# A change to a kernel

A Trainium2 kernel in raw Bass for eight cores. Each change is traced through the code before it is run; then its result is given, and at the end why.

## The inputs

From the reference program:

~~~python
kernel_name = 'mk_seq_postln_d1_jaxref_1024_7bf56a'
~~~

The reference program's inputs, by name, type and shape, before any split over the cores:

~~~text
L0_attn_h: float32 [8, 4096, 1024]
L0_attn_W_dkv: float32 [1024, 128]
L0_attn_b_dkv: float32 [128]
L0_attn_W_dq: float32 [1024, 128]
L0_attn_b_dq: float32 [128]
L0_attn_W_uk: float32 [128, 768]
L0_attn_b_uk: float32 [768]
L0_attn_W_uv: float32 [128, 1024]
L0_attn_b_uv: float32 [1024]
L0_attn_W_uq: float32 [128, 768]
L0_attn_b_uq: float32 [768]
L0_attn_W_qr: float32 [128, 256]
L0_attn_b_qr: float32 [256]
L0_attn_W_kr: float32 [1024, 256]
L0_attn_b_kr: float32 [256]
L0_attn_W_o: float32 [1024, 1024]
L0_attn_b_o: float32 [1024]
L0_ffn_kernel: float32 [1024, 1024]
L0_ffn_bias: float32 [1024]
L0_ffn_a: float32 [1024, 16]
L0_ffn_b: float32 [16, 1024]
~~~

## The kernel

This version passes the check below. Parts that the changes do not touch are left out, as marked.

~~~python
import numpy as np
import ml_dtypes
import concourse.bass as bass
import concourse.mybir as mybir
from concourse.bass_utils import run_bass_kernel_spmd
from contextlib import ExitStack
F32 = mybir.dt.float32
BF16 = mybir.dt.bfloat16
AF = mybir.ActivationFunctionType
ALU = mybir.AluOpType
AX = mybir.AxisListType
bfdt = ml_dtypes.bfloat16
D = 1024
H = 16
NP = H // 2
RANK = 16
MAGIC = 12582912.0
def _host_layout(inp, S):
# ... lines 19 to 54 left out
    cosT = np.zeros((128, S), f32)
    sinT = np.zeros((128, S), f32)
    for h in range(16):
        for j in range(8):
            r = 16 * j + h
            cosT[r] = cos4[:, j % 4]
            sinT[r] = (-sin4[:, j % 4]) if j < 4 else sin4[:, j % 4]
    bpad = np.zeros((128, 1024), f32)
    bpad[0:16] = np.asarray(inp["L0_ffn_b"], f32)
    return dict(
        Wq_cat=Wq_cat, bq_cat=bq_cat, Wk_cat=Wk_cat, bk_cat=bk_cat,
        Wqr_jm=Wqr_jm, bqr_jm=bqr_jm, Wkr_jm=Wkr_jm, bkr_jm=bkr_jm,
        cosT=cosT.astype(bfdt), sinT=sinT.astype(bfdt), bpad=bpad,
# ... lines 68 to 73 left out
        W_dkv=np.asarray(inp["L0_attn_W_dkv"], f32),
        W_dq=np.asarray(inp["L0_attn_W_dq"], f32),
        W_uv=np.asarray(inp["L0_attn_W_uv"], f32),
        W_o=np.asarray(inp["L0_attn_W_o"], f32),
        W_ffn=np.asarray(inp["L0_ffn_kernel"], f32),
        a_l=np.asarray(inp["L0_ffn_a"], f32),
# ... lines 80 to 86 stand in the diff
    "ld_wo0", "ld_wo1", "ld_wo2", "ld_wo3", "ld_wf0", "ld_wf1", "ld_wf2", "ld_wf3", "ld_wfk",
    "ld_x0", "ld_x1", "st_x0", "st_x1", "st_out0", "st_out1",
    "ld_xe0", "ld_xe1", "ld_xe2", "ld_xe3", "st_end",
    "init", "bias_in", "x1b_done", "bias_e",
    "mm_ckv", "mm_cq", "mm_kr", "mm_kn", "mm_v", "s_done", "pv_done", "mm_misc",
    "mm_oe", "tr_e", "mm_ze", "mm_fe",
    "ev_ckv", "ev_cq", "ev_kr", "ev_kn", "exp_done", "ln_rstd", "x1b_e", "x1t_e", "fin_e", "lnr_e",
    "rope_k", "ev_v", "rope_q", "ev_misc", "den_free", "rec_done", "nrm_done", "ln_dve",
    "wj_free", "wq1", "wqz", "wscl", "add_e", "bn_e", "mv_e", "x1_e", "z_e", "nb_e",
)
def build_program(S):
    NQT = S // 512
    NKC = S // 128
    NSP = S // 512
    NPAIR = NQT * NP
    NG = NPAIR * NKC
    TU = NP * NKC
    LAST = NQT - 1
    nc = bass.Bass("TRN2", target_bir_lowering=False)
    dr = {}
    def din(name, shape, dt=F32):
        dr[name] = nc.dram_tensor(name, list(shape), dt, kind="ExternalInput").ap()
    din("h", (S, D))
# ... lines 110 to 134 left out
    def scratch(name, shape, dt):
        return nc.dram_tensor(name, list(shape), dt, kind="Internal").ap()
    rotk_scr = scratch("rotk_scr", [256, S], BF16)
    rotq_scr = scratch("rotq_scr", [256, 1024], BF16)
    cq_scr = scratch("cq_scr", [128, S], BF16)
# ... lines 140 to 144 left out
    Ksb = sbt("Ksb", [128, NP * S], BF16)
    Vsb = sbt("Vsb", [128, NKC * 1024], BF16)
    Qsb = sbt("Qsb", [128, NP * 512], BF16)
# ... lines 148 to 152 left out
    wq_sb = sbt("wq_sb", [128, 1024], BF16)
    wqr_sb = sbt("wqr_sb", [128, 256], BF16)
    a_sb = sbt("a_sb", [128, 128], BF16)
    bpad_sb = sbt("bpad_sb", [128, 1024], BF16)
    bo_sb = sbt("bo_sb", [128, 1024], BF16)
    bf_sb = sbt("bf_sb", [128, 1024], BF16)
    ident_sb = sbt("ident_sb", [128, 128], BF16)
    ones_sb = sbt("ones_sb", [128, 32], BF16)
    cq_sb = sbt("cq_sb", [128, 512], BF16)
    cos_sb = sbt("cos_sb", [128, 512], BF16)
    sin_sb = sbt("sin_sb", [128, 512], BF16)
    qra = sbt("qra", [128, 512], BF16)
    qrs = sbt("qrs", [128, 512], BF16)
    qrc = sbt("qrc", [128, 512], BF16)
    rec = sbt("rec", [128, 256], F32)
    rbc = sbt("rbc", [128, 512], F32)
    zb_sb = sbt("zb_sb", [128, 128], BF16)
    bdkv_sb = sbt("bdkv_sb", [128, 1], F32)
    bdq_sb = sbt("bdq_sb", [128, 1], F32)
    bqc_sb = sbt("bqc_sb", [128, NP], F32)
    bkc_sb = sbt("bkc_sb", [128, NP], F32)
    bqr_sb = sbt("bqr_sb", [128, 2], F32)
    bkr_sb = sbt("bkr_sb", [128, 2], F32)
# ... lines 176 to 187 left out
    def bank(b):
        return PS[:, 512 * b:512 * (b + 1)]
# ... lines 190 to 203 left out
    hTb = (osb[:, 0:4096], osb[:, 4096:8192], wbuf[:, 0:4096], wbuf[:, 4096:8192])
    Xb = X.ap().bitcast(BF16)
    wdkv_sb, wdq_sb, wkr_sb = Xb[:, 0:1024], Xb[:, 1024:2048], Xb[:, 2048:4096]
    wk_sb, wuv_sb, buv_sb = Psb[:, 0:1024], Psb[:, 1024:2048], Psb[:, 2048:3072]
# ... lines 208 to 216 stand in the diff
    x1be = [Vsb[:, 1024 * i:1024 * (i + 1)] for i in range(4)]
# ... lines 218 to 223 stand in the diff
    for T in range(NQT):
        qt, nx = T - 1, T + 1
        tail, more = T > 0, nx < NQT
        seq = []
        if tail:
            seq.append((4, ("qp", T, 7)))
# ... lines 230 to 235 left out
        if more:
            for k in range(2):
                seq.append((106, ("qr", nx, k)))
            seq.append((112, ("qp", nx, 0)))
            seq.append((112, ("qp", nx, 1)))
        if tail:
            seq.append((114, ("tr", qt, 3)))
        if more:
            seq.append((112, ("qp", nx, 2)))
# ... lines 245 to 255 left out
        for lo, st in seq:
# ... lines 257 to 285 left out
    misc_no = {}
# ... lines 287 to 290 left out
    for p in range(NP):
        misc_no["qp", 0, p] = n_misc
        n_misc += 1
    for tm, _, st in events:
        g = int(tm) // 256 * TU + int((tm % 256) * TU / 256)
        bg_at.setdefault(min(g, NG - 1), []).append(st)
    for g in sorted(bg_at):
        for st in bg_at[g]:
            if st[0] in ("qr", "qp", "tr", "z") or (st[0], st[-1]) in (("o", 3), ("f", 4)):
                misc_no[st] = n_misc
                n_misc += 1
    def misc_of(st):
        last = {"o": 3, "f": 4}
        return misc_no[st[:4] + (last[st[0]],)] if st[0] in last else misc_no[st]
# ... lines 305 to 307 left out
    for P in range(NPAIR):
        for k, off in enumerate((1, 2, 3, 4, 5, 5, 5 + max(1, NKC // 4 - 1))):
            ep_at.setdefault(min((P + 1) * NKC + off, NG), []).append((P, k))
    with ExitStack() as ctx:
# ... lines 312 to 317 stand in the diff
        ld_wo = [sem["ld_wo%d" % c] for c in range(4)]
        ld_wf = [sem["ld_wf%d" % c] for c in range(4)]
# ... lines 320 to 324 left out
        def _(sp):
            for nm, dst in (("ident", ident_sb), ("bdkv", bdkv_sb), ("bdq", bdq_sb),
                            ("bq_cat", bqc_sb), ("bk_cat", bkc_sb),
# ... lines 328 to 349 stand in the diff
                                 ).then_inc(sem["ld_tabq"], 16)
                if st[0] == "rope":
                    sp.wait_ge(sem["ev_misc"], misc_no["qr", qt, 1] + 1)
                    sp.dma_start(out=rotq_scr[128:256, 512 * par:512 * (par + 1)],
                                 in_=qrc[:, :]).then_inc(sem["st_rqc"], 16)
                    sp.wait_ge(sem["rope_q"], 5 * qt + 5)
                    sp.dma_start(out=rotq_scr[0:128, 512 * par:512 * (par + 1)],
                                 in_=qra[:, :]).then_inc(sem["st_rqa"], 16)
                if st[0] == "qp":
                    p = st[2]
                    sp.wait_ge(sem["st_rqc"], 16 * (qt + 1))
                    sp.wait_ge(sem["st_rqa"], 16 * (qt + 1))
                    sp.wait_ge(sem["ev_misc"], misc_no[st] + 1)
                    for r0, hh in ((48, 2 * p), (112, 2 * p + 1)):
                        src = rotq_scr[:, 512 * par:512 * (par + 1)].rearrange(
                            "(b j s) c -> b j s c", b=2, j=8)[:, :, hh:hh + 1, :].rearrange(
# ... lines 366 to 389 stand in the diff
                        "(bj p two) c -> bj p two c", p=NP, two=2)[:, :, odd, :]
# ... lines 391 to 399 stand in the diff
                    if P:
                        sp.wait_ge(sem["nrm_done"], P)
                    for hh in range(2):
                        for q in range(2):
                            for r in range(2):
                                sp.dma_start(
                                    out=rbc[64 * hh + 32 * r:64 * hh + 32 * (r + 1),
                                            256 * q:256 * (q + 1)],
                                    in_=rec[64 * hh + 32 * q:64 * hh + 32 * (q + 1), :]
                                ).then_inc(sem["ld_rec"], 16)
            def tail_step(st):
                if st[0] == "xl":
# ... lines 412 to 420 left out
                    if ph == 1:
                        src = dr["h"][512 * qt + 128 * sub:512 * qt + 128 * (sub + 1), :]
                    else:
                        sp.wait_ge(st_x[sub % 2], 16 * (2 * qt + sub // 2 + 1))
                        src = x1_scr[128 * sub:128 * (sub + 1), :]
                    sp.dma_start(out=Xt(n), in_=src).then_inc(ld_x[n % 2], 16)
# ... lines 427 to 436 left out
                if st[0] == "wl":
# ... lines 438 to 442 left out
                    else:
                        sp.wait_ge(sem["mm_kr"], 2 * NSP)
                        sp.wait_ge(sem["mm_cq"], NSP)
# ... lines 446 to 458 left out
            for g in range(NG + 1):
# ... lines 460 to 473 left out
                if g == xe_at:
                    sp.wait_ge(sem["s_done"], xe_at)
                    for i in range(4):
                        sp.dma_start(out=XE[i], in_=dr["h"][512 * LAST + 128 * i:
# ... lines 478 to 485 left out
            sp.wait_ge(st_out[0], 16 * 2 * LAST)
            sp.wait_ge(st_out[1], 16 * 2 * LAST)
# ... lines 488 to 517 stand in the diff
            gp.memset(eps_sb[:, :], 1e-5).then_inc(sem["init"], 1)
            gp.memset(zb_sb[:, :], 0.0).then_inc(sem["init"], 1)
            gp.memset(ones_sb[:, :], 1.0).then_inc(sem["init"], 1)
            for s in range(2, NSP):
                load_h(s)
            gp.dma_start(out=a_sb[:, :].rearrange("p (c n) -> p c n", n=RANK),
                         in_=dr["a_l"].rearrange("(c p) n -> p c n", p=128)
                         ).then_inc(sem["ld_tail"], 16)
            gp.dma_start(out=bpad_sb[:, :], in_=dr["bpad"]).then_inc(sem["ld_tail"], 16)
            gp.wait_ge(sem["ld_krot"], 32 * NSP)
            for half in range(2):
                gp.dma_start(
                    out=wo_p[:, 4096 * half:4096 * (half + 1)].rearrange("p (j k) -> p j k", k=1024),
                    in_=dr["W_o"][512 * half:512 * (half + 1), :].rearrange("(j p) k -> p j k", p=128)
                ).then_inc(sem["st_wo"], 16)
            gp.wait_ge(sem["rope_k"], 5 * NSP)
            gp.dma_start(out=bo_sb[:, :], in_=dr["b_o"].partition_broadcast(128)
                         ).then_inc(sem["ld_tail"], 16)
            gp.dma_start(out=bf_sb[:, :], in_=dr["b_ffn"].partition_broadcast(128)
                         ).then_inc(sem["ld_tail"], 16)
            def tail_step(st):
                if st[0] == "xl":
# ... lines 540 to 544 left out
                    gp.tensor_tensor(Xt(n), Xt(n), (bo_sb if ph == 1 else bf_sb)[:, :], op=ALU.add
                                     ).then_inc(sem["bias_in"], 1)
                if st[0] == "la":
# ... lines 548 to 551 left out
                    gp.tensor_tensor(vare[:, :], mv[:, 1:2], eps_sb[:, 0:1], op=ALU.add
# ... lines 553 to 556 left out
                if st[0] == "ap" and st[2] == 1:
# ... lines 558 to 562 left out
                    elif sub:
                        gp.wait_ge(sem["mm_misc"], misc_no["tr", qt, sub - 1] + 1)
                    else:
                        gp.wait_ge(sem["mm_misc"], misc_no["tr", qt - 1, 3] + 1)
                    gp.tensor_copy(x1b[:, :], Xt(n)).then_inc(sem["x1b_done"], 1)
                if st[0] == "wo":
                    qt, c = st[1:]
                    if qt < 0:
                        gp.wait_ge(sem["st_wo"], 32)
                        gp.wait_ge(sem["mm_cq"], NSP)
                    else:
                        gp.wait_ge(sem["mm_misc"], misc_no["f", qt, 3, 1, 4] + 1)
                    gp.dma_start(out=wbuf[:, 2048 * c:2048 * (c + 1)],
                                 in_=wo_p[:, 2048 * c:2048 * (c + 1)]).then_inc(ld_wo[c], 16)
                if st[0] == "wf":
                    qt, c = st[1:]
                    gp.wait_ge(sem["st_wf"], 128)
                    gp.wait_ge(sem["mm_misc"], misc_no["o", qt, 3, 1, 3] + 1)
# ... lines 581 to 586 left out
            gp.memset(Vsb[:, 4096:4608], 0.0).then_inc(sem["init"], 1)
            for i in range(4):
                gp.wait_ge(ld_xe[i], 16)
                gp.wait_ge(sem["ld_tail"], 64)
                gp.tensor_tensor(XE[i], XE[i], bo_sb[:, :], op=ALU.add).then_inc(sem["bias_e"], 1)
            for i in range(4):
                gp.wait_ge(sem["x1_e"], i + 1)
                gp.tensor_tensor(XE[i], XE[i], bf_sb[:, :], op=ALU.add).then_inc(sem["bias_e"], 1)
        @block.tensor
# ... lines 596 to 669 stand in the diff
                    sub, half, c2 = st[2:]
                    if c2 == 0:
                        pe.wait_ge(sem["ev_misc"], misc_of(st))
                    for c in (2 * c2, 2 * c2 + 1):
                        if sub == 0 and half == 0:
                            pe.wait_ge(sem["nrm_done"], NP * qt + c + 1)
                            if c % 2 == 0:
                                pe.wait_ge(ld_wo[c2], 16 * (qt + 1))
                        m = pe.matmul(bank(7), osb_tok(qt, sub, c),
# ... lines 679 to 682 left out
                if st[0] == "tr":
                    sub = st[2]
                    pe.wait_ge(sem["ev_misc"], misc_no[st])
# ... lines 686 to 690 left out
                if st[0] == "z":
                    sub = st[2]
                    pe.wait_ge(sem["ev_misc"], misc_no[st])
# ... lines 694 to 699 left out
                if st[0] == "f":
                    sub, half, c2 = st[2:]
                    if c2 == 0:
                        pe.wait_ge(sem["ev_misc"], misc_of(st))
                    if sub == 0 and half == 0 and c2 < 4:
                        pe.wait_ge(ld_wf[c2], 16 * (qt + 1))
                    for c in range(2 * c2, min(8, 2 * c2 + 2)):
                        pe.matmul(bank(7), osb_tok(qt, sub, c),
                                  wbuf[:, 1024 * c + 512 * half:1024 * c + 512 * (half + 1)],
                                  start=(c == 0), stop=False)
                    if c2 == 4:
                        pe.matmul(bank(7), zb_sb[:, :], bpad_sb[:, 512 * half:512 * (half + 1)],
                                  start=False, stop=True).then_inc(sem["mm_misc"], 1)
            def scores(g):
                qt, p, kc = g // TU, (g // NKC) % NP, g % NKC
                b0 = 1024 * (g % 2)
                if g == 0:
# ... lines 717 to 725 stand in the diff
                    pe.wait_ge(ld_qr[p], 32 * (qt + 1))
                for hh in range(2):
                    rows = slice(64 * hh, 64 * (hh + 1))
                    k0 = S * p + 128 * kc
                    m = pe.matmul(PS[:, b0 + 512 * hh:b0 + 512 * (hh + 1)],
                                  Ksb[rows, k0:k0 + 128], Qsb[rows, 512 * p:512 * (p + 1)],
                                  tile_position=(64 * hh, 0))
                m.then_inc(sem["s_done"], 1)
            def values(g):
# ... lines 735 to 740 stand in the diff
                    pe.wait_ge(sem["exp_done"], u + 1)
                    p0 = 1024 * (u % 4)
                    for j in range(4):
                        v0 = 1024 * (u % NKC) + 128 * p + 32 * j
                        pe.matmul(PS[32 * j:32 * (j + 1), b0:b0 + 512], Vsb[:, v0:v0 + 32],
# ... lines 746 to 769 left out
            pe.wait_ge(sem["ev_misc"], n_misc)
            for i in range(4):
                for half in range(2):
                    for c in range(8):
                        if i == 0 and half == 0:
                            pe.wait_ge(sem["nrm_done"], NP * LAST + c + 1)
# ... lines 776 to 795 left out
            def ffn(i):
                if i == 0:
                    pe.wait_ge(sem["ld_wfk"], 64)
                for half in range(2):
                    if half:
                        pe.wait_ge(sem["z_e"], i + 1)
                    for c in range(8):
                        pe.matmul(bank(2 * i + half), osb_tok(LAST, i, c),
# ... lines 804 to 807 left out
                    pe.matmul(bank(2 * i + half), zbe[i], bpad_sb[:, 512 * half:512 * (half + 1)],
                              start=False, stop=True).then_inc(sem["mm_fe"], 1)
            for i in range(5):
                if i < 4:
                    turn(i)
                    lora(i)
                if i >= 1:
# ... lines 815 to 852 stand in the diff
            cell = [wjs[:, 32 * i:32 * (i + 1)] for i in range(4)]
            def inv_std(i, ph):
# ... lines 855 to 857 left out
                act.activation(cell[i][:, c0 + 14:c0 + 15], cell[i][:, c0 + 13:c0 + 14], AF.Ln,
                               bias=eps_sb[:, 0:1]).then_inc(sem["lnr_e"], 1)
# ... lines 860 to 862 left out
            for i in range(5):
                if i < 4:
                    inv_std(i, 0)
                    act.wait_ge(sem["nb_e"], i + 1)
                    act.activation(x1be[i], XE[i], AF.Identity, bias=cell[i][:, 14:15],
# ... lines 868 to 874 left out
            for i in range(4):
                inv_std(i, 1)
                act.wait_ge(sem["nb_e"], 4 + i + 1)
                for hf in range(2):
                    act.activation(XE[i][:, 512 * hf:512 * (hf + 1)],
                                   XE[i][:, 512 * hf:512 * (hf + 1)], AF.Identity,
                                   bias=cell[i][:, 30:31], scale=cell[i][:, 31:32]
# ... lines 882 to 893 stand in the diff
                qt = st[1]
                if st[0] == "qr":
                    blk = st[2]
                    dve.wait_ge(sem["mm_misc"], misc_no[st] + 1)
                    if qt:
# ... lines 899 to 940 stand in the diff
                    dve.wait_ge(sem["pv_done"], (P + 1) * NKC)
                    if P:
                        dve.wait_ge(sem["ld_rec"], 128 * P)
                    dve.tensor_copy(rec[:, :], PS[:, 3072:3328]).then_inc(sem["den_free"], 1)
                if 1 <= k <= 4:
# ... lines 946 to 948 left out
                    dve.reciprocal(rec[:, cols], rec[:, cols]).then_inc(sem["rec_done"], 1)
                if k == 6:
                    dve.wait_ge(sem["ld_rec"], 128 * (P + 1))
                    if qt >= 2 and p == 0:
                        dve.wait_ge(sem["mm_misc"], misc_no["f", qt - 2, 3, 1, 4] + 1)
                    dve.tensor_tensor(osb_pair(qt, p), bank(4 + P % 2), rbc[:, :], op=ALU.mult
# ... lines 955 to 961 left out
            def tail_step(st):
                if (st[0], st[-1]) in (("o", 3), ("f", 4)):
# ... lines 964 to 968 left out
                    dve.tensor_tensor(Xh(n, half), bank(7), Xh(n, half), op=ALU.add
                                      ).then_inc(sem["ev_misc"], 1)
                    dve.wait_ge(sem["ev_misc"], m + 1)
# ... lines 972 to 977 left out
                if st[0] == "tr":
                    qt, sub = st[1:]
                    dve.wait_ge(sem["mm_misc"], misc_no[st] + 1)
                    dve.tensor_copy(osb_sub(qt, sub),
                                    PSb[:, 7168:8192].rearrange("p (c t) -> p c t", t=128)
                                    ).then_inc(sem["ev_misc"], 1)
                if st[0] == "z":
                    qt, sub = st[1:]
                    dve.wait_ge(sem["mm_misc"], misc_no[st] + 1)
                    if qt == 0 and sub == 0:
                        dve.wait_ge(sem["init"], 4)
                    dve.tensor_copy(zb_sb[0:16, :], PS[0:16, 3584:3712]).then_inc(sem["ev_misc"], 1)
                if st[0] == "wj":
# ... lines 991 to 999 left out
                    if j >= 8:
                        dve.wait_ge(sem["wscl"], 4)
                        dve.tensor_scalar(Xt(j), Xt(j), scl[:, 2:3], MAGIC, op0=ALU.mult,
# ... lines 1003 to 1010 stand in the diff
                                          op1=ALU.mult).then_inc(sem["wqz"], 1)
                if st[0] == "ws":
# ... lines 1013 to 1020 left out
            for g in range(NG + 1):
                for P, k in ep_at.get(g, ()):
                    ep_step(P, k)
                for st in bg_at.get(g, ()):
                    if st[0] in ("qr", "qp", "rope"):
                        q_step(st)
# ... lines 1027 to 1083 left out
def kernel(**inputs):
    h_all = np.asarray(inputs["L0_attn_h"], np.float32)
    B, S, _ = h_all.shape
# ... lines 1087 to 1098 left out
~~~

## The check

Each version is built for the chip and then run in the instruction-level simulator with its race detector on. The run must end, and the outputs must be finite and agree with the reference within bounds. A version can fail by a data race, a semaphore race, a deadlock, NaN or inf, wrong values, a read of memory that it has not written, or a refusal by the build. The simulator fills memory that was never written with NaN and refuses most reads of bytes that still belong to an earlier tile.

## Change 1, to the kernel above

~~~diff
--- before.py
+++ after.py
@@ -80,7 +80,8 @@
     )
 SEMS = (
     "ld_small", "ld_buv", "ld_wdkv", "ld_wdq", "ld_wkr", "ld_wk", "ld_wuv", "ld_wq", "ld_tail",
-    "ld_ht0", "ld_ht1", "ld_ht2", "ld_ht3", "ld_tabk", "ld_tabq", "st_cq0", "st_cq1", "st_rk",
+    "ld_ht0", "ld_ht1", "ld_ht2", "ld_ht3", "ld_tabk0", "ld_tabk1", "ld_h0", "ld_tabq", "st_cq0", "st_cq1",
+    "st_rk0", "st_rk1",
     "ld_krot", "ld_cq", "st_rqa", "st_rqc",
     "ld_qr0", "ld_qr1", "ld_qr2", "ld_qr3", "ld_qr4", "ld_qr5", "ld_qr6", "ld_qr7",
     "ld_rec", "st_wo", "st_wf", "ld_wj0", "ld_wj1", "st_max", "ld_max",
@@ -208,9 +209,16 @@
     ckv_sb = (Psb[:, 3072:3584], Psb[:, 3584:4096])
     cqst = (x1b[:, 0:512], x1b[:, 512:1024])
     rbcb = rbc.ap().bitcast(BF16)
-    kra, krs = rbcb[:, 0:512], rbcb[:, 512:1024]
-    krc = rec.ap().bitcast(BF16)
-    kcos, ksin = bo_sb[:, 0:512], bf_sb[:, 0:512]
+    krs = rbcb[:, 512:1024]
+    v_last = 1024 * (NKC - 4)
+    kra = (Vsb[:, v_last:v_last + 512], rbcb[:, 0:512])
+    krc = (Vsb[:, v_last + 512:v_last + 1024], rec.ap().bitcast(BF16))
+    kcos = (bo_sb[:, 0:512], bo_sb[:, 512:1024])
+    ksin = (bf_sb[:, 0:512], bf_sb[:, 512:1024])
+    def ht_total(s):
+        return 32 * (s // 4 + 1) - (16 if s % 4 == 0 else 0)
+    def cq_stores(s):
+        return s // 2 if s % 2 == 0 else s // 2 + 1
     KsbF = Ksb.ap().bitcast(F32)
     wfk = Ksb[:, 0:8192]
     XE = [KsbF[:, 4096 + 1024 * i:4096 + 1024 * (i + 1)] for i in range(4)]
@@ -218,6 +226,8 @@
     zbe = [Vsb[:, 4096 + 128 * i:4096 + 128 * (i + 1)] for i in range(4)]
     wfk_at = LAST * TU + NKC * 8192 // S
     xe_at = LAST * TU + NKC * 16384 // S
+    q0_at = [(s, k) for s in range(1, NSP + 1) for k in ((0, 2) if NSP > 4 else (0, 2, 4))][:10]
+    q0_steps = [("qr", 0, 0), ("qr", 0, 1)] + [("qp", 0, p) for p in range(NP)]
     events = []
     def at(tile, t, st):
         events.append((tile * 256 + t, len(events), st))
@@ -312,6 +322,8 @@
         sem = {n: ctx.enter_context(nc.semaphore(n)) for n in SEMS}
         block = ctx.enter_context(nc.Block())
         ld_ht = [sem["ld_ht%d" % b] for b in range(4)]
+        st_rk = (sem["st_rk0"], sem["st_rk1"])
+        ld_tabk = (sem["ld_tabk0"], sem["ld_tabk1"])
         st_cq = (sem["st_cq0"], sem["st_cq1"])
         ld_qr = [sem["ld_qr%d" % p] for p in range(8)]
         ld_wj = (sem["ld_wj0"], sem["ld_wj1"])
@@ -328,22 +340,20 @@
                             ("bqr_jm", bqr_sb), ("bkr_jm", bkr_sb)):
                 sp.dma_start(out=dst[:, :], in_=dr[nm]).then_inc(sem["ld_small"], 16)
             def tables_k(s):
-                if s:
-                    sp.wait_ge(sem["rope_k"], 5 * s)
-                sp.dma_start(out=kcos, in_=dr["cosT"][:, 512 * s:512 * (s + 1)]
-                             ).then_inc(sem["ld_tabk"], 16)
-                sp.dma_start(out=ksin, in_=dr["sinT"][:, 512 * s:512 * (s + 1)]
-                             ).then_inc(sem["ld_tabk"], 16)
+                sp.dma_start(out=kcos[s % 2], in_=dr["cosT"][:, 512 * s:512 * (s + 1)]
+                             ).then_inc(ld_tabk[s % 2], 16)
+                sp.dma_start(out=ksin[s % 2], in_=dr["sinT"][:, 512 * s:512 * (s + 1)]
+                             ).then_inc(ld_tabk[s % 2], 16)
             def q_step(st):
                 qt, par = st[1], st[1] % 2
                 tau = 512 * qt
                 if st[0] == "ql":
-                    sp.wait_ge(st_cq[par], 16 * (qt // 2 + 1))
                     if qt:
+                        sp.wait_ge(st_cq[par], 16 * cq_stores(qt))
                         sp.wait_ge(sem["mm_misc"], misc_no["qp", qt - 1, 7] + 1)
                         sp.wait_ge(sem["rope_q"], 5 * qt)
-                    sp.dma_start(out=cq_sb[:, :], in_=cq_scr[:, tau:tau + 512]
-                                 ).then_inc(sem["ld_cq"], 16)
+                        sp.dma_start(out=cq_sb[:, :], in_=cq_scr[:, tau:tau + 512]
+                                     ).then_inc(sem["ld_cq"], 16)
                     sp.dma_start(out=cos_sb[:, :], in_=dr["cosT"][:, tau:tau + 512]
                                  ).then_inc(sem["ld_tabq"], 16)
                     sp.dma_start(out=sin_sb[:, :], in_=dr["sinT"][:, tau:tau + 512]
@@ -366,24 +376,9 @@
                             "b j s c -> (b j s) c")
                         sp.dma_start(out=Qsb[r0:r0 + 16, 512 * p:512 * (p + 1)], in_=src
                                      ).then_inc(ld_qr[p], 16)
-            Q0 = [("ql", 0), ("rope", 0)] + [("qp", 0, p) for p in range(NP)]
-            tables_k(0)
-            for s in range(NSP):
+            def rot_load(s):
                 tau = 512 * s
-                sp.wait_ge(sem["ev_kr"], 2 * s + 2)
-                sp.dma_start(out=rotk_scr[128:256, tau:tau + 512], in_=krc
-                             ).then_inc(sem["st_rk"], 16)
-                sp.wait_ge(sem["ev_cq"], s + 1)
-                sp.dma_start(out=cq_scr[:, tau:tau + 512], in_=cqst[s % 2]
-                             ).then_inc(st_cq[s % 2], 16)
-                sp.wait_ge(sem["rope_k"], 5 * s + 5)
-                sp.dma_start(out=rotk_scr[0:128, tau:tau + 512], in_=kra
-                             ).then_inc(sem["st_rk"], 16)
-                if s + 1 < NSP:
-                    tables_k(s + 1)
-                if s == 1:
-                    q_step(Q0[0])
-                sp.wait_ge(sem["st_rk"], 32 * (s + 1))
+                sp.wait_ge(st_rk[s % 2], 32 * (s // 2 + 1))
                 sp.wait_ge(sem["ev_kn"], 8 * (s + 1))
                 for r0, odd in ((48, 0), (112, 1)):
                     src = rotk_scr[:, tau:tau + 512].rearrange(
@@ -391,9 +386,35 @@
                     dst = Ksb[r0:r0 + 16, 0:NP * S].rearrange("r (p c) -> r p c", c=S)[
                         :, :, tau:tau + 512]
                     sp.dma_start(out=dst, in_=src).then_inc(sem["ld_krot"], 16)
+            tables_k(0)
+            tables_k(1)
+            for s in range(NSP):
+                tau = 512 * s
+                sp.wait_ge(sem["ev_kr"], 2 * s + 2)
+                sp.dma_start(out=rotk_scr[128:256, tau:tau + 512], in_=krc[s % 2]
+                             ).then_inc(st_rk[s % 2], 16)
+                sp.wait_ge(sem["rope_k"], 5 * s + 5)
+                sp.dma_start(out=rotk_scr[0:128, tau:tau + 512], in_=kra[s % 2]
+                             ).then_inc(st_rk[s % 2], 16)
+                if s + 2 < NSP:
+                    tables_k(s + 2)
+                if s:
+                    sp.wait_ge(sem["ev_cq"], s + 1)
+                    sp.dma_start(out=cq_scr[:, tau:tau + 512], in_=cqst[s % 2]
+                                 ).then_inc(st_cq[s % 2], 16)
+                    rot_load(s - 1)
+                if s == 0:
+                    q_step(("ql", 0))
                 if s == 2:
-                    for st in Q0[1:]:
-                        q_step(st)
+                    q_step(("rope", 0))
+                if s >= 3:
+                    for p in range(NP):
+                        if q0_at[2 + p][0] == s - 1 or (s == 3 and q0_at[2 + p][0] < s - 1):
+                            q_step(("qp", 0, p))
+            rot_load(NSP - 1)
+            for p in range(NP):
+                if q0_at[2 + p][0] >= NSP - 1:
+                    q_step(("qp", 0, p))
             def ep_step(P, k):
                 if k == 5:
                     sp.wait_ge(sem["rec_done"], 4 * (P + 1))
@@ -488,30 +509,31 @@
             sp.wait_ge(sem["st_end"], 16 * 8)
         @block.gpsimd
         def _(gp):
-            gp.dma_start(out=wdkv_sb, in_=dr["W_dkv"].rearrange("(c p) n -> p c n", p=128)
-                         ).then_inc(sem["ld_wdkv"], 16)
             def load_h(s):
                 b = s % 4
                 if s >= 4:
                     gp.wait_ge(sem["mm_cq"], s - 3)
                 if s >= 2:
-                    gp.wait_ge(ld_ht[(s - 2) % 4], 32 * ((s - 2) // 4 + 1))
+                    gp.wait_ge(ld_ht[(s - 2) % 4], ht_total(s - 2))
                 for k in range(2):
                     gp.dma_start(
                         out=hTb[b][:, 2048 * k:2048 * (k + 1)].rearrange("p (c t) -> p c t", t=512),
                         in_=dr["hT"][512 * k:512 * (k + 1), 512 * s:512 * (s + 1)].rearrange(
-                            "(c p) t -> p c t", p=128)).then_inc(ld_ht[b], 16)
+                            "(c p) t -> p c t", p=128)
+                    ).then_inc(sem["ld_h0"] if s == 0 and k == 0 else ld_ht[b], 16)
+            gp.dma_start(out=wdkv_sb, in_=dr["W_dkv"].rearrange("(c p) n -> p c n", p=128)
+                         ).then_inc(sem["ld_wdkv"], 16)
             load_h(0)
             gp.dma_start(out=wkr_sb.rearrange("p (c k) -> p c k", k=256),
                          in_=dr["Wkr_jm"].rearrange("(c p) k -> p c k", p=128)
                          ).then_inc(sem["ld_wkr"], 16)
             gp.dma_start(out=wdq_sb, in_=dr["W_dq"].rearrange("(c p) n -> p c n", p=128)
                          ).then_inc(sem["ld_wdq"], 16)
+            load_h(1)
             gp.dma_start(out=wk_sb, in_=dr["Wk_cat"]).then_inc(sem["ld_wk"], 16)
             gp.dma_start(out=wuv_sb, in_=dr["W_uv"]).then_inc(sem["ld_wuv"], 16)
             gp.dma_start(out=buv_sb, in_=dr["b_uv"].partition_broadcast(128)
                          ).then_inc(sem["ld_buv"], 16)
-            load_h(1)
             gp.dma_start(out=wq_sb[:, :], in_=dr["Wq_cat"]).then_inc(sem["ld_wq"], 16)
             gp.dma_start(out=wqr_sb[:, :], in_=dr["Wqr_jm"]).then_inc(sem["ld_wq"], 16)
             gp.memset(half_sb[:, :], -0.5).then_inc(sem["init"], 1)
@@ -596,74 +618,90 @@
         def _(pe):
             def q_step(st):
                 qt = st[1]
-                n = misc_no[st] if st[0] != "rope" else 0
+                n = misc_no[st]
+                out = bank(7) if qt else bank(1)
                 if st[0] == "qr":
                     blk = st[2]
                     if blk == 0:
-                        pe.wait_ge(sem["ld_cq"], 16 * (qt + 1))
-                        if qt == 0:
+                        if qt:
+                            pe.wait_ge(sem["ld_cq"], 16 * qt)
+                        else:
                             pe.wait_ge(sem["ld_wq"], 32)
-                            pe.wait_ge(sem["ev_v"], 24)
                     if n:
                         pe.wait_ge(sem["ev_misc"], n)
-                    pe.matmul(bank(7), wqr_sb[:, 128 * blk:128 * (blk + 1)], cq_sb[:, :]
+                    pe.matmul(out, wqr_sb[:, 128 * blk:128 * (blk + 1)], cq_sb[:, :]
                               ).then_inc(sem["mm_misc"], 1)
                 if st[0] == "qp":
                     p = st[2]
                     pe.wait_ge(sem["ev_misc"], n)
-                    pe.matmul(bank(7), wq_sb[:, 128 * p:128 * (p + 1)], cq_sb[:, :]
+                    pe.matmul(out, wq_sb[:, 128 * p:128 * (p + 1)], cq_sb[:, :]
                               ).then_inc(sem["mm_misc"], 1)
-            for s in range(NSP):
+            def ckv_mm(s):
                 hT = hTb[s % 4]
-                ckv = ckv_sb[s % 2]
-                pe.wait_ge(ld_ht[s % 4], 32 * (s // 4 + 1))
                 if s == 0:
                     pe.wait_ge(sem["ld_wdkv"], 16)
+                    pe.wait_ge(sem["ld_h0"], 16)
                 else:
                     pe.wait_ge(sem["ev_ckv"], s)
+                    pe.wait_ge(ld_ht[s % 4], ht_total(s))
                 for c in range(8):
+                    if s == 0 and c == 4:
+                        pe.wait_ge(ld_ht[0], ht_total(0))
                     m = pe.matmul(bank(0), wdkv_sb[:, 128 * c:128 * (c + 1)],
                                   hT[:, 512 * c:512 * (c + 1)], start=(c == 0), stop=(c == 7))
                 m.then_inc(sem["mm_ckv"], 1)
-                if s == 0:
-                    pe.wait_ge(sem["ld_wkr"], 16)
+            def kr_cq_mm(s, n):
+                hT, c = hTb[s % 4], n % 8
+                if n < 16:
+                    blk = n // 8
+                    if n == 0 and s == 0:
+                        pe.wait_ge(sem["ld_wkr"], 16)
+                    if c == 0 and s:
+                        pe.wait_ge(sem["ev_kr"], 2 * s - 1 + blk)
+                    m = pe.matmul(bank(2 + blk),
+                                  wkr_sb[:, 256 * c + 128 * blk:256 * c + 128 * (blk + 1)],
+                                  hT[:, 512 * c:512 * (c + 1)], start=(c == 0), stop=(c == 7))
+                    if c == 7:
+                        m.then_inc(sem["mm_kr"], 1)
                 else:
-                    pe.wait_ge(sem["ev_kr"], 2 * s)
-                for blk in range(2):
-                    for c in range(8):
-                        m = pe.matmul(bank(2 + blk),
-                                      wkr_sb[:, 256 * c + 128 * blk:256 * c + 128 * (blk + 1)],
-                                      hT[:, 512 * c:512 * (c + 1)], start=(c == 0), stop=(c == 7))
-                    m.then_inc(sem["mm_kr"], 1)
-                if s == 0:
-                    pe.wait_ge(sem["ld_wdq"], 16)
-                else:
-                    pe.wait_ge(sem["ev_cq"], s)
-                for c in range(8):
+                    if n == 16 and s == 0:
+                        pe.wait_ge(sem["ld_wdq"], 16)
+                    if n == 16 and s:
+                        pe.wait_ge(sem["ev_cq"], s)
+                        done = sum(1 for a, _ in q0_at if a <= s)
+                        pe.wait_ge(sem["ev_misc"], done)
                     m = pe.matmul(bank(1), wdq_sb[:, 128 * c:128 * (c + 1)],
                                   hT[:, 512 * c:512 * (c + 1)], start=(c == 0), stop=(c == 7))
-                m.then_inc(sem["mm_cq"], 1)
-                pe.wait_ge(sem["ev_ckv"], s + 1)
-                if s == 0:
+                    if c == 7:
+                        m.then_inc(sem["mm_cq"], 1)
+            def kv_mm(s, k):
+                ckv = ckv_sb[s % 2]
+                if k == 0:
+                    pe.wait_ge(sem["ev_ckv"], s + 1)
+                if s == 0 and k == 0:
                     pe.wait_ge(sem["ld_wk"], 16)
                     pe.wait_ge(sem["ld_wuv"], 16)
-                if s == 3:
-                    pe.wait_ge(sem["ev_misc"], 10)
+                if 8 * s + k >= 2:
+                    pe.wait_ge(sem["ev_kn"], 8 * s + k - 1)
+                pe.matmul(bank(4 + k % 2), wk_sb[:, 128 * k:128 * (k + 1)], ckv
+                          ).then_inc(sem["mm_kn"], 1)
+                i, half = k // 2, k % 2
+                if 8 * s + k >= 2:
+                    pe.wait_ge(sem["ev_v"], 8 * s + k - 1)
+                pe.matmul(bank(6 + half), ckv[:, 128 * i:128 * (i + 1)],
+                          wuv_sb[:, 512 * half:512 * (half + 1)]).then_inc(sem["mm_v"], 1)
+            for s in range(NSP + 1):
+                if s < NSP:
+                    ckv_mm(s)
                 for k in range(8):
-                    if 8 * s + k >= 2:
-                        pe.wait_ge(sem["ev_kn"], 8 * s + k - 1)
-                    pe.matmul(bank(4 + k % 2), wk_sb[:, 128 * k:128 * (k + 1)], ckv
-                              ).then_inc(sem["mm_kn"], 1)
-                    i, half = k // 2, k % 2
-                    if 8 * s + k >= 2:
-                        pe.wait_ge(sem["ev_v"], 8 * s + k - 1)
-                    pe.matmul(bank(6 + half), ckv[:, 128 * i:128 * (i + 1)],
-                              wuv_sb[:, 512 * half:512 * (half + 1)]).then_inc(sem["mm_v"], 1)
-                if s == 2:
-                    q_step(("qr", 0, 0))
-                    q_step(("qr", 0, 1))
-                    for p in range(NP):
-                        q_step(("qp", 0, p))
+                    if s:
+                        kv_mm(s - 1, k)
+                    if (s, k) in q0_at:
+                        pe.wait_ge(sem["ev_cq"], s)
+                        q_step(q0_steps[q0_at.index((s, k))])
+                    if s < NSP:
+                        for n in range(3 * k, 3 * k + 3):
+                            kr_cq_mm(s, n)
             def tail_step(st):
                 qt = st[1]
                 if st[0] == "o":
@@ -717,9 +755,10 @@
                     pe.wait_ge(sem["ev_ckv"], NSP)
                     pe.wait_ge(sem["ev_cq"], NSP)
                     pe.wait_ge(sem["ev_kr"], 2 * NSP)
-                    pe.wait_ge(sem["ev_kn"], 8 * NSP)
-                    pe.wait_ge(sem["ev_v"], 8 * NSP)
-                    pe.wait_ge(sem["ld_krot"], 32 * NSP)
+                    pe.wait_ge(sem["ev_misc"], 10)
+                if g < NKC and kc % 4 == 0:
+                    pe.wait_ge(sem["ev_kn"], 8 * (kc // 4 + 1))
+                    pe.wait_ge(sem["ld_krot"], 32 * (kc // 4 + 1))
                 if g >= 2:
                     pe.wait_ge(sem["exp_done"], g - 1)
                 if kc == 0:
@@ -735,6 +774,9 @@
                 P, p = g // NKC, (g // NKC) % NP
                 b0 = 2048 + 512 * (P % 2)
                 first, last = g % NKC == 0, g % NKC == NKC - 2
+                if g == 0:
+                    pe.wait_ge(sem["ev_kn"], 8 * NSP)
+                    pe.wait_ge(sem["ev_v"], 8 * NSP)
                 if first and P >= 2:
                     pe.wait_ge(sem["nrm_done"], P - 1)
                 for u in (g, g + 1):
@@ -815,38 +857,45 @@
                     ffn(i - 1)
         @block.scalar
         def _(act):
-            for s in range(NSP):
-                tau = 512 * s
-                act.wait_ge(sem["mm_ckv"], s + 1)
+            def kr_evac(s, blk):
+                if s >= 2:
+                    act.wait_ge(st_rk[s % 2], 32 * (s // 2))
+                act.wait_ge(sem["mm_kr"], 2 * s + blk + 1)
+                act.activation((krc if blk else kra)[s % 2], bank(2 + blk), AF.Identity,
+                               bias=bkr_sb[:, blk:blk + 1]).then_inc(sem["ev_kr"], 1)
+            for s in range(NSP + 1):
                 if s == 0:
                     act.wait_ge(sem["ld_small"], 16 * 7)
-                if s >= 2:
-                    act.wait_ge(sem["mm_v"], 8 * (s - 1))
-                act.activation(ckv_sb[s % 2], bank(0), AF.Identity, bias=bdkv_sb[:, 0:1]
-                               ).then_inc(sem["ev_ckv"], 1)
-                if s:
-                    act.wait_ge(sem["st_rk"], 32 * s)
-                act.wait_ge(sem["mm_kr"], 2 * s + 1)
-                act.activation(kra, bank(2), AF.Identity, bias=bkr_sb[:, 0:1]
-                               ).then_inc(sem["ev_kr"], 1)
-                act.wait_ge(sem["mm_kr"], 2 * s + 2)
-                act.activation(krc, bank(3), AF.Identity, bias=bkr_sb[:, 1:2]
-                               ).then_inc(sem["ev_kr"], 1)
-                act.wait_ge(sem["mm_cq"], s + 1)
-                if s >= 2:
-                    act.wait_ge(st_cq[s % 2], 16 * (s // 2))
-                act.activation(cqst[s % 2], bank(1), AF.Identity, bias=bdq_sb[:, 0:1]
-                               ).then_inc(sem["ev_cq"], 1)
-                for p in range(NP):
-                    act.wait_ge(sem["mm_kn"], 8 * s + p + 1)
-                    act.activation(Ksb[:, S * p + tau:S * p + tau + 512], bank(4 + p % 2),
-                                   AF.Identity, bias=bkc_sb[:, p:p + 1]).then_inc(sem["ev_kn"], 1)
+                if s < NSP:
+                    act.wait_ge(sem["mm_ckv"], s + 1)
+                    if s >= 2:
+                        act.wait_ge(sem["mm_v"], 8 * (s - 1))
+                    act.activation(ckv_sb[s % 2], bank(0), AF.Identity, bias=bdkv_sb[:, 0:1]
+                                   ).then_inc(sem["ev_ckv"], 1)
+                for k in range(8):
+                    if s:
+                        t0 = S * k + 512 * (s - 1)
+                        act.wait_ge(sem["mm_kn"], 8 * (s - 1) + k + 1)
+                        act.activation(Ksb[:, t0:t0 + 512], bank(4 + k % 2), AF.Identity,
+                                       bias=bkc_sb[:, k:k + 1]).then_inc(sem["ev_kn"], 1)
+                    if s < NSP and k == 2:
+                        kr_evac(s, 0)
+                    if s < NSP and k == 5:
+                        kr_evac(s, 1)
+                if s < NSP:
+                    act.wait_ge(sem["mm_cq"], s + 1)
+                    if s >= 3:
+                        act.wait_ge(st_cq[s % 2], 16 * cq_stores(s - 2))
+                    act.activation(cqst[s % 2] if s else cq_sb[:, :], bank(1), AF.Identity,
+                                   bias=bdq_sb[:, 0:1]).then_inc(sem["ev_cq"], 1)
             for g in range(NG):
                 act.wait_ge(sem["s_done"], g + 1)
                 if g >= 4:
                     act.wait_ge(sem["pv_done"], g - 3)
                 if g == 0:
                     act.wait_ge(sem["init"], 4)
+                if g == 2:
+                    act.wait_ge(sem["ev_v"], 8 * NSP)
                 act.activation(Psb[:, 1024 * (g % 4):1024 * (g % 4 + 1)],
                                PS[:, 1024 * (g % 2):1024 * (g % 2 + 1)],
                                AF.Exp, scale=0.125).then_inc(sem["exp_done"], 1)
@@ -882,12 +931,14 @@
                                    ).then_inc(sem["fin_e"], 1)
         @block.vector
         def _(dve):
-            def rotate(a, sw, cos, sin, name, n0):
+            def rot_swap(a, sw, name):
                 dve.tensor_copy(sw[0:64, :], a[64:128, :]).then_inc(sem[name], 1)
                 dve.tensor_copy(sw[64:128, :], a[0:64, :]).then_inc(sem[name], 1)
+            def rot_mult(a, sw, cos, sin, name, n0):
                 dve.wait_ge(sem[name], n0 + 2)
                 dve.tensor_tensor(a, a, cos, op=ALU.mult).then_inc(sem[name], 1)
                 dve.tensor_tensor(sw, sw, sin, op=ALU.mult).then_inc(sem[name], 1)
+            def rot_add(a, sw, name, n0):
                 dve.wait_ge(sem[name], n0 + 4)
                 dve.tensor_tensor(a, a, sw, op=ALU.add).then_inc(sem[name], 1)
             def q_step(st):
@@ -899,42 +950,53 @@
                         dve.wait_ge(sem["st_rqc" if blk else "st_rqa"], 16 * qt)
                     if qt == 0 and blk == 0:
                         dve.wait_ge(sem["ld_small"], 16 * 7)
-                    dve.tensor_scalar((qrc if blk else qra)[:, :], bank(7), bqr_sb[:, blk:blk + 1],
+                    dve.tensor_scalar((qrc if blk else qra)[:, :], bank(7 if qt else 1), bqr_sb[:, blk:blk + 1],
                                       None, op0=ALU.add).then_inc(sem["ev_misc"], 1)
                 if st[0] == "rope":
                     dve.wait_ge(sem["ld_tabq"], 32 * (qt + 1))
                     dve.wait_ge(sem["ev_misc"], misc_no["qr", qt, 0] + 1)
                     if qt:
                         dve.wait_ge(sem["rope_q"], 5 * qt)
-                    rotate(qra[:, :], qrs[:, :], cos_sb[:, :], sin_sb[:, :], "rope_q", 5 * qt)
+                    rot_swap(qra[:, :], qrs[:, :], "rope_q")
+                    rot_mult(qra[:, :], qrs[:, :], cos_sb[:, :], sin_sb[:, :], "rope_q", 5 * qt)
+                    rot_add(qra[:, :], qrs[:, :], "rope_q", 5 * qt)
                 if st[0] == "qp":
                     p = st[2]
                     dve.wait_ge(sem["mm_misc"], misc_no[st] + 1)
                     if qt:
                         dve.wait_ge(sem["s_done"], ((qt - 1) * NP + p + 1) * NKC)
-                    dve.tensor_scalar(Qsb[:, 512 * p:512 * (p + 1)], bank(7), bqc_sb[:, p:p + 1],
+                    dve.tensor_scalar(Qsb[:, 512 * p:512 * (p + 1)], bank(7 if qt else 1), bqc_sb[:, p:p + 1],
                                       None, op0=ALU.add).then_inc(sem["ev_misc"], 1)
-            for s in range(NSP):
-                dve.wait_ge(sem["ev_kr"], 2 * s + 1)
-                dve.wait_ge(sem["ld_tabk"], 32 * (s + 1))
-                if s:
-                    dve.wait_ge(sem["rope_k"], 5 * s)
-                rotate(kra, krs, kcos, ksin, "rope_k", 5 * s)
-                if s == 0:
+            def v_evac(s, k):
+                i, half = k // 2, k % 2
+                if s == 0 and k == 0:
                     dve.wait_ge(sem["ld_buv"], 16)
+                if s == NSP - 1 and k == 0:
+                    dve.wait_ge(st_rk[0], 32 * (NSP // 2))
+                dve.wait_ge(sem["mm_v"], 8 * s + k + 1)
+                v0 = 1024 * (4 * s + i) + 512 * half
+                dve.tensor_tensor(Vsb[:, v0:v0 + 512], bank(6 + half),
+                                  buv_sb[:, 512 * half:512 * (half + 1)], op=ALU.add
+                                  ).then_inc(sem["ev_v"], 1)
+            for s in range(NSP + 1):
+                a, n0 = kra[s % 2], 5 * s
                 for k in range(8):
-                    i, half = k // 2, k % 2
-                    dve.wait_ge(sem["mm_v"], 8 * s + k + 1)
-                    v0 = 1024 * (4 * s + i) + 512 * half
-                    dve.tensor_tensor(Vsb[:, v0:v0 + 512], bank(6 + half),
-                                      buv_sb[:, 512 * half:512 * (half + 1)], op=ALU.add
-                                      ).then_inc(sem["ev_v"], 1)
-                if s == 2:
-                    q_step(("qr", 0, 0))
-                    q_step(("qr", 0, 1))
-                    q_step(("rope", 0))
-                    for p in range(NP):
-                        q_step(("qp", 0, p))
+                    if s:
+                        v_evac(s - 1, k)
+                    if (s, k) in q0_at:
+                        q_step(q0_steps[q0_at.index((s, k))])
+                    if s < NSP and k == 3:
+                        dve.wait_ge(sem["ev_kr"], 2 * s + 1)
+                        if s:
+                            dve.wait_ge(sem["rope_k"], n0)
+                        rot_swap(a, krs, "rope_k")
+                    if s < NSP and k == 4:
+                        dve.wait_ge(ld_tabk[s % 2], 32 * (s // 2 + 1))
+                        rot_mult(a, krs, kcos[s % 2], ksin[s % 2], "rope_k", n0)
+                    if s < NSP and k == 5:
+                        rot_add(a, krs, "rope_k", n0)
+                    if s == 1 and k == 7:
+                        q_step(("rope", 0))
             def ep_step(P, k):
                 qt, p = P // NP, P % NP
                 if k == 0:
@@ -1003,8 +1065,8 @@
                                           op1=ALU.add).then_inc(sem["wq1"], 1)
                         dve.wait_ge(sem["wq1"], j - 7)
                         if j == 8:
-                            dve.wait_ge(st_cq[0], 16 * ((NSP + 1) // 2))
-                            dve.wait_ge(st_cq[1], 16 * (NSP // 2))
+                            dve.wait_ge(st_cq[0], 16 * cq_stores(NSP - 2))
+                            dve.wait_ge(st_cq[1], 16 * cq_stores(NSP - 1))
                         else:
                             dve.wait_ge(sem["st_wf"], 16 * (j - 8))
                         dve.tensor_scalar(x1b[:, :], Xt(j), MAGIC, scl[:, 1:2], op0=ALU.subtract,
~~~

### Trace

1. The hunks in order.
- SEMS: `ld_tabk` and `st_rk` split by parity; `ld_h0` added.
- Aliases: `kra`, `krc`, `kcos`, `ksin` become pairs, with `kra[0]`, `krc[0]` in the last span of `Vsb`; `ht_total`, `cq_stores` added.
- `q0_at`, `q0_steps`: places for the ten tile-0 query steps.
- SP: tables two spans ahead; `ql` for tile 0 without a cq load; `rot_load` one span late; Q0 loads spread out.
- Pool: `load_h(1)` moved up, first half of h on `ld_h0`.
- PE: kv of span s-1 mixed with kr/cq of span s; Q0 on bank 1; score waits on `ev_kn`, `ld_krot` per span; `values(0)` waits.
- ACT and DVE: the matching order, `cq_sb` written by ACT, `ev_v` wait at g=2, rope split in three.
- The waits before the x1b quantisation use `cq_stores`.

2. Sizes. The old code ran Q0 at s=2 and waited at s=3, so NSP is at least 4. `XE` ends at 8192 fp32 words of `Ksb`, which is NP*S/2 at S=2048. With NSP=4, `q0_at` is (1,0),(1,2),(1,4),(2,0),(2,2),(2,4),(3,0),(3,2),(3,4),(4,0). With NSP=8 it is (1,0),(1,2) up to (5,0),(5,2). Both have ten.

3. Can Q0 and cq collide on bank 1? A Q0 matmul waits `ev_cq >= s`, so cq of s-1 is out. The cq group starts at n=16, inside k=5, after every Q0 slot of that span (k at most 4), and waits `ev_misc >= done`: 3 at s=1, 6 at s=2, 9 at s=3. The score at g=0 waits for `ev_misc` 10. Bank 1 is ordered.

4. Other banks. kr blk 0 waits `ev_kr >= 2s-1`, the eviction of (s-1,0); blk 1 waits 2s. kn and v wait for item 8s+k-2. A group's `start` clears bits in its own bank only, per the Trainium skill's PSUM page, so mixing the groups across banks 1 to 7 loses no sums.

5. Does `cq_sb` hold tile 0 before the first read? ACT writes it at s=0 and raises `ev_cq` to 1; PE waits for that at (1,0). The next writer, `ql` for tile 1, waits for `mm_misc` of qp 7 and signals `ld_cq` 16, matching `16 * qt`. `cq_stores` gives 1,1,2 for s=1,2,3, and the ACT wait at s=3 is 16. At s=2 `cqst[0]` has no earlier store. The counts agree.

6. h loads. `ht_total` is 16, 32, 32, 32, 48 for s=0..4. PE reads c=0..3 after `ld_h0` and c=4..7 after `ld_ht[0] >= 16`. The separate semaphore means the half that landed is known. This closes.

7. Rope buffers. `kr_evac` at s=2 waits `st_rk[0] >= 32`, both stores of span 0. Span s+1 stores use the parity whose wait `rot_load(s-1)` has already passed on SP, so no `st_rk` wait mixes spans. Tables of s+2 are issued after `rope_k >= 5s+5`. `krs` is reused after `rope_k >= 5s`.

8. Is `Vsb` overwritten under a store? With S=2048 `kra[0]` begins at 12288. V of span 3, k=0, writes there after `st_rk[0] >= 64`, the stores of spans 0 and 2, kra and krc alike. k=1 follows on DVE. No clash there.

9. Is there a cycle? At s, PE reaches the end of kr blk 0 in k=2, needing only DVE's k=0. ACT then evicts kr after kn k=2, and DVE waits for that at k=3. SP's `rot_load(s-1)` needs `ev_kn` 8s from ACT's iteration s. SP's rope at s=2 needs DVE's rope at (1,7), whose tables came at s=0. For NSP=4, SP issues qp 0..3 at s=3 and 4..7 after the loop; for NSP=8, pairs at s=3..6. All eight are issued once. No cycle appears.

10. Score start. ACT overwrites `Psb` at g=0,1 after PE's projections; g=2 would hit `buv_sb`, covered by `ev_v` 8*NSP. `values(0)` waits for banks 4 to 7. `rec` and `rbc` are touched after `pv_done` NKC, behind the last `ld_krot` wait.

11. The `ld_krot` waits. The old text was one wait, `pe.wait_ge(sem["ld_krot"], 32 * NSP)`, the full total. The new one is `pe.wait_ge(sem["ld_krot"], 32 * (kc // 4 + 1))`: 32 at kc=0, 64 at kc=4, 96 at kc=8, 128 at kc=12. All spans' DMAs signal the same semaphore: `sp.dma_start(out=dst, in_=src).then_inc(sem["ld_krot"], 16)`, two per span. Is span 0's pair complete before span 1's is issued?

12. SP issues `rot_load(0)` in iteration 1 and `rot_load(1)` in iteration 2. Between them SP waits on `ev_kr`, `rope_k`, `ev_cq`, `st_rk` and `ev_kn`, none signalled by the rotation loads. `rot_load(1)` waits `st_rk[1] >= 32` and `ev_kn >= 16`. No printed line on SP waits for `ld_krot`; Pool waits only for the total. So no `ld_krot` wait orders the DMAs of one span before those of the next.

13. Does the shared SP queue order them? The Trainium skill's DMA page says completion is not FIFO per issuing engine, and that two DMAs in flight on one semaphore can let a wait pass before the first has fully landed. Unless another wait shows PE that span 0's pair has landed, value 32 can be met by one DMA of span 0 and one of span 1, or by partial counts of several. `ev_misc`, `ev_cq` and `ev_kr` at g=0 have no wait for `ld_krot` behind them. `ev_kn` orders the projection eviction. The waits for 64 and 96 raise the same question; by the counts alone only 128 is unambiguous. The data read, rows 48..63 and 112..127 of `Ksb`, is then unprotected in principle too.

14. Weighing. Banks, tables, `st_rk`, cq and the V alias close by counting. What stays open is the partial-count wait on `ld_krot`, likely reachable at the first score on every run since the missing order is in the program. The first report expected is on the semaphore, where different increments can meet the wait; the unordered `Ksb` read is its consequence. A simulator that accepts queue order for these loads would let it pass. The forecast is a semaphore race.

Verdict before the run: it fails with a semaphore race (chance of passing: 17 in 100).

### Result

The version failed with a semaphore race.

~~~text
SemaphoreRace: PE (I-3029) waits for semaphore $121 ld_krot >= 192, which can be met by SP (I-167) (incremented it to 176), SP (I-168) (incremented it to 192) and also by SP (I-167) (incremented it to 176), SP (I-168) (incremented it to 192), SP (I-192) (incremented it to 256): on hardware the wait may pass after either.
~~~

## Trying a fix

Steps 11 to 13 found this. The message's 192 is `32 * (kc // 4 + 1)` for span 5: I-167 and I-168 complete the count, while span 6's pair, reaching 208 and 224, is ordered neither after them nor after the wait. `rot_load` must order each pair behind the preceding pair's completion; one SP wait covers every partial total.

~~~diff
--- before.py
+++ after.py
@@ -379,4 +379,6 @@
             def rot_load(s):
                 tau = 512 * s
+                if s:
+                    sp.wait_ge(sem["ld_krot"], 32 * s)
                 sp.wait_ge(st_rk[s % 2], 32 * (s // 2 + 1))
                 sp.wait_ge(sem["ev_kn"], 8 * (s + 1))
~~~

Before pair s is issued, SP has seen `32 * s`, so later increments follow every count that PE's wait for an earlier span uses. The increments being waited for were issued by earlier `rot_load` calls and depend on nothing later, so no cycle is added. The staggered `st_rk`, `ld_tabk`, `st_cq` and `ld_ht` counts close by recount. The remaining risk is a fault after the first scores, hidden by this report, perhaps in left-out lines. Chance of passing: 85 in 100.

The patched version passed the check.

The pass confirms that ordering each pair behind the preceding one removes the report; the patched version was not run on a chip. The patch cures the fault, since every total on `ld_krot` that a wait names now has one meaning. It gives up the overlap between the rotation loads of neighbouring spans. One semaphore per span would also give each wait one meaning, without a wait on SP.

## Why change 1 failed

The Trainium skill's DMA page gives the rule: while two DMAs in flight share a semaphore, a wait can pass before the first has fully landed. Before the change, PE's only wait was for the full total, which no subset of the loads can reach, so no order between spans was needed. On a chip the split waits could let PE read `Ksb` rows 48 to 63 and 112 to 127 before they land, giving wrong scores (not run).

The trace in hindsight. Steps 11 to 13 decided it, and their argument holds for the reported wait, but some of the trace's counts fit only NSP=4.

The message's counts show at least eight spans. With eight, PE's waits run 32, 64, up to 256, and by the counts alone only the last is unambiguous; step 11's list and step 13's "only 128 is unambiguous" are for NSP=4. Step 3's counts of 3, 6 and 9 are too: with eight spans `q0_at` has two steps per span, so `done` is 2, 4, 6, 8, 10 at s=1 to 5, and the order on bank 1 still holds. In step 8, `kra[0]` begins at 28672 and DVE waits for `st_rk[0] >= 128`; that order holds as well.

Step 14 called the fault reachable at the first score; the report came at kc=20. The run reported none of the earlier partial waits. Step 14's doubt whether queue order would be accepted is settled for the reported wait: it was not enough. The patched version passed, so the check found no second fault behind this one.

To carry over. When a wait for a DMA semaphore's full total is split into waits for partial totals, check for each wait that every increment it does not count is ordered after the increments that it counts, or after the wait itself. A wait on the issuing queue before each next group gives the first order; separate semaphores for the groups in flight remove the question.
